# Transformer layer: routed two-expert feed-forward before and after multi-head attention

A Trainium2 kernel in raw Bass, and a series of changes to it. Each change is traced through the code, then its result is given.

The kernel is written as one program per engine, and every engine walks the same list `order` of stages, acting on those it owns. Each stage gets a plan position in `master`, computed from constants such as `PASS_AT`, `PART_AT` and the lags, so positions fix each engine's program order. For a feed-forward item, tokens are normalised into `xs_rows`, scattered by expert into `x_sorted`, loaded transposed into `x_t`, multiplied with split fp16 weights, stored to `y_sorted` and gathered back into `x_of(b)` with an accumulating DMA. Attention for each batch starts with `stats`, `rstd` and `norm` on the gathered rows and runs in four head groups. Counting semaphores such as `gathered`, `stats_done` and `xn_ready` order the engines.

## The inputs

The reference program's inputs, by name, type and shape:

~~~text
L0_attn_x: float32 [8, 512, 256]
L0_attn_rms_w: float32 [256]
L0_attn_Wq: float32 [256, 256]
L0_attn_Wk: float32 [256, 256]
L0_attn_Wv: float32 [256, 256]
L0_attn_Wo: float32 [256, 256]
L0_ffn_gate_w: float32 [2, 256]
L0_ffn_w_gate: float32 [2, 1024, 256]
L0_ffn_w_up: float32 [2, 1024, 256]
L0_ffn_w_down: float32 [2, 256, 1024]
~~~

## The kernel

This version passes the check below. Parts that the changes do not touch are left out, as marked.

~~~python
from contextlib import ExitStack
import concourse.bass as bass
from concourse import mybir
F32 = mybir.dt.float32
F32R = mybir.dt.float32r
BF16 = mybir.dt.bfloat16
F16 = mybir.dt.float16
I32 = mybir.dt.int32
ALU = mybir.AluOpType
ACT = mybir.ActivationFunctionType
AX = mybir.AxisListType
P = 128
B, S, D = 8, 512, 256
E, FF = 2, 1024
H = 16
HD = D // H
T = S // P
KB = D // P
FB = FF // P
EPS = 1e-5
HUGE = 3e38
QPART = [0, 1, 0, 1]
KPART = [0, 0, 1, 1]
ROWS = HD * len(QPART)
MAX_ROWS = 2
MAX_AT_ROW = ROWS + 1
VW = 2 * HD + 1
HALVES = 2
HH = H // HALVES
GROUPS = 4
HG = H // GROUPS
PAIRS = HG // 2
ATTN_EXP = 5
MAX_SCALE = 2.0**15
TWO_SCALES = 2.0**113 * (1 + 0x7800 / 2**23)
WQ, WK, WV, WO = 0, D, 2 * D, 3 * D
QF = FB // 2
WE = 2 * 2 * KB * FF
DE = 2 * FB * D
XSCALE = 2.0**11
XW = D + 16
H_SCALE = 2.0**-54
PASSES = [[("first", 0)], [("first", 1)], [("first", 2), ("first", 3)], [("first", 4), ("first", 5)], [("second", 0)],
          [("second", 1)], [("first", 6)], [("first", 7), ("second", 2)], [("second", 3), ("second", 4)],
          [("second", 5)], [("second", 6)], [("second", 7)]]
ITEMS = [(n, i, what, b) for n, batches in enumerate(PASSES) for i, (what, b) in enumerate(batches)]
ITEM_OF = {(what, b): k for k, (n, i, what, b) in enumerate(ITEMS)}
SLOTS = [T * len(batches) + 1 for batches in PASSES]
ITEM_AT, SLOT_AT = [0], [0]
for batches, slots in zip(PASSES, SLOTS):
    ITEM_AT.append(ITEM_AT[-1] + len(batches))
    SLOT_AT.append(SLOT_AT[-1] + slots)
UNITS = [(n, s, q) for n, slots in enumerate(SLOTS) for s in range(slots) for q in range(2)]
MAX_SLOTS = max(SLOTS)
PLACES = MAX_SLOTS * P
MAX_COUNT = 2**10
XBUFS = 6
ROUTES = 4
ONES_UNIT = 8
SPARE = [u for u, (n, s, q) in enumerate(UNITS) if q == 1 and n in (0, 1, len(PASSES) - 1)]
LAST_EARLY = max(u for u in SPARE if UNITS[u][0] < 2)
FIRST_LATE = min(u for u in SPARE if UNITS[u][0] >= 2)
S_FILLS = [[(0, 3, 0)], [(1, 3, 0)], [(0, 0, 0), (0, 2, 128)], [(1, 0, 0), (1, 2, 128)], [(0, 1, 0), (1, 1, 256)]]
ST_FILLS = [[(0, 0, 0)], [(1, 0, 0)], [(0, 1, 0), (0, 3, 384)], [(1, 1, 0), (1, 3, 384)], [(0, 2, 0), (1, 2, 256)]]
KINDS = len(S_FILLS)
FILLS = KINDS * PAIRS
PARTS = B * GROUPS
PROJ = [("q", 0), ("k", 0), ("v", 0), ("v", 1), ("q", 1), ("k", 1)]
NP = len(PROJ)
GU_PIECES, DOWN_PIECES = 8, 4
PIECES = GU_PIECES + DOWN_PIECES + KB
UNIT_POINTS = 6
SLOT_POINTS = 2 * UNIT_POINTS
PASS_AT = [SLOT_POINTS * at for at in SLOT_AT[:4]] + [336, 396, 462, 522, 630, 738, 798, 865]
PART_AT = 115
PART_POINTS = 21
FILL_POINTS = PART_POINTS / 10
LEAD = 33
PAIR_LAG = 9
NORM_AT = [-40, -39.5, -38.5, -36, -34, -32.4]
RESIDUAL_AT = -33
PROJ_AT = [-30.7, -28.2, -25.7, -23.2, -20.7, -18.2]
STORE_LAG = 1.0
QK_IN_AT = [-22, -16, -14, -14]
MAX_PARTS_AT = 21.5
ROW_MAX_AT = 24
SOFTMAX_AT = 31
PV_LAG = 3
ROW_MIN_LAG = 0.0
HID_LAG = 0.0
TANH_LAG = 0.0
EXP_LAG = 0.0
COEF_LAG = 1.0
GATHER_LAG = 8
UPDATE_LAG = 16
OUT_AT = [122, 123.5, 125.5, 127.5]
ROUTE_STEPS = [("l_stats", 0, 0.0), ("l_stats", 1, 0.5), ("l_rstd", 0, 1.5), ("l_norm", 0, 4.0),
               ("l_split", 0, 6.0), ("l_dlogit", 0, 6.0), ("l_low", 0, 8.5), ("l_exp", 0, 10.5), ("l_prefix", 0, 11.0),
               ("l_pos", 0, 11.2), ("l_coef", 0, 13.0), ("l_scatter", 0, 14.5), ("l_load", 0, 19.0)]
START_AT = {("l_stats", 0): -60, ("l_stats", 1): -59.9, ("l_rstd", 0): -59.8, ("l_norm", 0): -59.7,
            ("l_split", 0): -59.6, ("l_dlogit", 0): -57.5, ("l_low", 0): -56.5, ("l_exp", 0): -56.4, ("l_prefix", 0): -55.9,
            ("l_pos", 0): -55.8, ("l_coef", 0): -55.7, ("l_scatter", 0): -55, ("l_load", 0): -54}
MAX_AT = [-59, -58, -57, -56, -55, -54, -53, -52, -51.2, -51, -46.8, -46.6]
SCALE_AT = [-50.5, 3.9, 23]
SPLIT_AT = [-50, -49, -48, -47, -46, 1.2, 2.2, 4, 5, 7, 13, 15, 26, 28]
def part_at(p, point):
    return PART_AT + PART_POINTS * p + point
def master():
    plan = []
    def put(at, *stage):
        plan.append((at, len(plan), stage))
# ... lines 112 to 120 left out
        put(p + 1 + TANH_LAG, "tanh", u)
        put(p + 3 + HID_LAG, "hid", u)
        put(p + 5.5, "h_split", u)
        if q:
            put(p + 11.3, "y_out", u // 2)
            put(p + 12.3, "y_store", u // 2)
    for k, (n, i, what, b) in enumerate(ITEMS):
        end = PASS_AT[n] + SLOT_POINTS * SLOTS[n] + 5.2 * i
        put(end + GATHER_LAG, "y_gather", k)
        put(end + UPDATE_LAG, "x_update", k)
        at = PASS_AT[n] - LEAD - PAIR_LAG * (len(PASSES[n]) - 1 - i)
        if what == "second":
            at = max(at, part_at(GROUPS * b, OUT_AT[3] + 1))
        elif b >= 2:
            put(at - 8, "x_load", b)
        for stage, part, off in ROUTE_STEPS:
            if stage == "l_load":
                if i == len(PASSES[n]) - 1:
                    put(START_AT[stage, part] if n == 0 else at + off, stage, n)
# ... lines 140 to 177 left out
    def __init__(self, eng, sem):
        self.eng, self.sem, self.n = eng, sem, 0
    def __call__(self, ins):
        self.n += 1
        ins.then_inc(self.sem, 1)
        self.eng.wait_ge(self.sem, self.n)
def macaron(nc, x, rms_w, gate_w, w_gate, w_up, w_down, w_attn, out):
    with ExitStack() as ctx:
        def sb(name, shape, dt):
            return ctx.enter_context(nc.sbuf_tensor(name, shape, dt))
        def bank(name):
            return ctx.enter_context(nc.psum_tensor(name, [P, S], F32))
        def sem(name):
            return ctx.enter_context(nc.semaphore(name))
        def sems(name, n):
            return [sem(f"{name}{i}") for i in range(n)]
        w16 = sb("w16", [P, E * WE], F16)
        wd16 = sb("wd16", [P, E * DE], F16)
        wa_hi = sb("wa_hi", [P, KB, 4 * D], F32R)
        wa_lo = sb("wa_lo", [P, KB, 4 * D], F32R)
        x_buf = [sb(f"x_buf{n}", [P, T, D], F32) for n in range(XBUFS)]
        o_buf = sb("o_buf", [P, T, D], F32)
        xn_f = sb("xn_f", [P, T, D], F32)
        xs_rows = sb("xs_rows", [P, T, XW], F32)
        xs = xs_rows[:, :, 0:D].bitcast(F16).rearrange("p i (a d) -> p i a d", a=2)
        xs_coef = xs_rows[:, :, D:D + 1]
        x_t = [sb(f"x_t{n}", [P, 2 * KB * PLACES], F16) for n in range(2)]
        ys = [sb(f"ys{n}", [P, D], F32) for n in range(2)]
        zeros = sb("zeros", [P, XW], F32)
        xt_hi = sb("xt_hi", [P, KB, S], F32R)
        xt_lo = sb("xt_lo", [P, KB, S], F32R)
        hid = sb("hid", [P, 2, S], F32)
        h_hi = sb("h_hi", [P, 2, S], F16)
        h_lo = sb("h_lo", [P, 2, S], BF16)
        qt = sb("qt", [P, H, S], F16)
        kt = sb("kt", [P, H, S], F16)
        v_parts = [sb(f"v_parts{n}", [P, T, H, VW], F16) for n in range(2)]
        area = sb("area", [P, 11 * S], F32)
        xn = area[:, 0:T * D].rearrange("p (i d) -> p i d", i=T)
        qk_parts = area[:, 2 * S:4 * S].bitcast(F16).rearrange("p (c r n) -> p c r n", c=2, r=2)
        p_f32 = area[:, 4 * S:7 * S].rearrange("p (r n) -> p r n", r=3)
        p_f16 = area[:, 7 * S:11 * S].bitcast(F16).rearrange("p (k r n) -> p k r n", k=2, r=4)
        p_hi, p_lo = p_f16[:, 0], p_f16[:, 1]
        ident = sb("ident", [P, P], F32)
# ... lines 222 to 269 left out
        g_scale = sb("g_scale", [P, 1], F32)
        y_inv = sb("y_inv", [P, 1], F32)
        s_scale = sb("s_scale", [P, 1], F32)
        ps_g, ps_u, ps_y = bank("ps_g"), bank("ps_u"), bank("ps_y")
        ps_w = [bank(f"ps_w{n}") for n in range(3)]
        ps_v = [bank(f"ps_v{n}") for n in range(2)]
        ps_o = [v[:, 0:2 * T * VW].rearrange("p (h i c) -> p h i c", h=2, i=T) for v in ps_v]
        qk_scratch = nc.dram_tensor("qk_scratch", [2 * HALVES, 2, HH, HD, S], F16, kind="Internal").ap()
        max_scratch = nc.dram_tensor("max_scratch", [GROUPS, MAX_ROWS * HG * T, P], F16, kind="Internal").ap()
        x_sorted = [nc.dram_tensor(f"x_sorted{n}", [PLACES, XW], F32, kind="Internal").ap() for n in range(2)]
        y_sorted = [nc.dram_tensor(f"y_sorted{n}", [PLACES, D], F32, kind="Internal").ap() for n in range(2)]
        w_in = sems("w_in", PIECES)
        small_in, x_in, x_out = sem("small_in"), sems("x_in", B), sems("x_out", B)
        max_saved, max_in = sem("max_saved"), sem("max_in")
        qk_saved, qk_loaded = sems("qk_saved", HALVES), sems("qk_loaded", GROUPS)
        zeroed, scattered, xt_loaded = sems("zeroed", 2), sem("scattered"), sem("xt_loaded")
        y_saved, gathered = sems("y_saved", 2), sems("gathered", 2)
        const_ready, ones_ready, diff_ready = sem("const_ready"), sem("ones_ready"), sem("diff_ready")
        zero_ready, v_ones_ready = sem("zero_ready"), sem("v_ones_ready")
# ... lines 289 to 291 left out
        w_hi_done, w_ready = sem("w_hi_done"), sem("w_ready")
        l_stats, l_rstd, l_xn, l_hi, l_lo = sem("l_stats"), sem("l_rstd"), sem("l_xn"), sem("l_hi"), sem("l_lo")
        l_dlogit, l_exp, l_prefix, l_pos = sem("l_dlogit"), sem("l_exp"), sem("l_prefix"), sem("l_pos")
        stats_done, rstd_done, res_scale_done = sem("stats_done"), sem("rstd_done"), sem("res_scale_done")
        xn_ready = sem("xn_ready")
        t_done, xt_hi_done, xt_lo_done = sem("t_done"), sem("xt_hi_done"), sem("xt_lo_done")
        g_done, u_done, tanh_done = sem("g_done"), sem("u_done"), sem("tanh_done")
        gated, h_done = sem("gated"), sem("h_done")
        h_hi_done, h_lo_done = sem("h_hi_done"), sem("h_lo_done")
        down_done, y_copied = sem("down_done"), sem("y_copied")
        l_coef, coef_loaded, coef_done, y_inv_done = sem("l_coef"), sems("coef_loaded", 2), sem("coef_done"), sem("y_inv_done")
        proj_done, part1_done, part2_done = sem("proj_done"), sem("part1_done"), sem("part2_done")
        min_done = sem("min_done")
        s_done, max_done, max_parts_done, mt_done, max_rows_done = (
            sem("s_done"), sem("max_done"), sem("max_parts_done"), sem("mt_done"), sem("max_rows_done"))
        st_done, exp_done, pv_done = sem("st_done"), sem("exp_done"), sem("pv_done")
        s_scale_done = sem("s_scale_done")
        lo_done, lo_pool_done = sem("lo_done"), sem("lo_pool_done")
        o_summed, o_normed, wo_done, x_c_ready = sem("o_summed"), sem("o_normed"), sem("wo_done"), sem("x_c_ready")
        dve_link, pool_link = sem("dve_link"), sem("pool_link")
        def flat(ap):
            return ap.rearrange("p a b -> p (a b)")
        def w_at(kind, part, kb, f):
            return ((kind * 2 + part) * KB + kb) * FF + f
        def wd_at(part, f):
            return (part * FB + f) * D
# ... lines 318 to 338 left out
        halves = (range(T // 2), range(T // 2, T))
        def x_of(b):
            return x_buf[b % XBUFS]
        sets = {st[1:3]: n for n, st in enumerate([st for st in order if st[0] == "transpose" and st[3] == 0])}
# ... lines 343 to 355 left out
        def lo_of(f):
            if f % KINDS == KINDS - 1:
                return lo_pool_done, f // KINDS + 1
            return lo_done, f - f // KINDS + 1
        def y_stores(n, parity):
            return 16 * ((SLOT_AT[n + 1] + 1 - parity) // 2)
        def gate_bank(u):
            return ps_v[0] if u in SPARE else ps_g
        def up_bank(u):
            return ps_v[1] if u in SPARE else ps_u
        def bank_user(u):
            same = [v for v in range(max(u - 2, 0), u) if (v in SPARE) == (u in SPARE)]
            return same[-1] if same else None
        def x_t_of(n):
            return x_t[n % 2][:, 0:2 * KB * P * SLOTS[n]].rearrange("p (c t) -> p c t", c=2 * KB)
        block = ctx.enter_context(nc.Block())
        @block.sync
        def _(sp):
            def batch_view(ap, b):
                return ap[b].rearrange("(i p) d -> p i d", p=P)
            sp.dma_start(x_of(0)[:], batch_view(x, 0)).then_inc(x_in[0], 16)
            sp.dma_start(o_buf[:, 0:E, :], gate_w.partition_broadcast(P)).then_inc(small_in, 16)
            sp.dma_start(rms_col[:], rms_w).then_inc(small_in, 16)
            def zero(n, blocks):
                for i in blocks:
                    sp.dma_start(x_sorted[n][i * P:(i + 1) * P, :], zeros[:]).then_inc(zeroed[n], 16)
            for w in range(PIECES):
                sp.dma_start(stage[w], raw[w]).then_inc(w_in[w], 16)
                if w == GU_PIECES // 2 - 1:
                    sp.wait_ge(zero_ready, 1)
                    zero(0, range(SLOTS[0]))
                elif w == GU_PIECES + DOWN_PIECES - 1:
                    sp.dma_start(x_of(1)[:], batch_view(x, 1)).then_inc(x_in[1], 16)
            for st in order:
                what = st[0]
                if what == "x_load":
                    b = st[1]
                    if b >= XBUFS:
                        sp.wait_ge(x_out[b - XBUFS], 16)
                    elif b >= 3:
                        sp.wait_ge(w_ready, PIECES)
                    sp.dma_start(x_of(b)[:], batch_view(x, b)).then_inc(x_in[b], 16)
                elif what == "l_load":
                    n = st[1]
                    sp.wait_ge(scattered, 64 * ITEM_AT[n + 1])
                    if n >= 2:
                        sp.wait_ge(u_done, 2 * SLOT_AT[n - 1])
                    sp.dma_start_transpose(x_t_of(n), x_sorted[n % 2][0:P * SLOTS[n], 0:D].bitcast(F16)).then_inc(xt_loaded, 16)
                    if n >= 2:
                        sp.wait_ge(coef_done, n - 1)
                    sp.dma_start(coef_in[n % 2][:, 0:SLOTS[n]].unsqueeze(2), x_sorted[n % 2][
                        0:P * SLOTS[n], D:D + 1].rearrange("(s p) c -> p s c", p=P),
                        allow_slow_non_contiguous=True).then_inc(coef_loaded[n % 2], 16)
                    if n == 0:
                        zero(1, range(MAX_SLOTS))
                        zero(0, range(SLOTS[0], MAX_SLOTS))
                elif what == "x_update" and ITEMS[st[1]][2] == "second":
                    k = st[1]
                    b = ITEMS[k][3]
                    sp.wait_ge(gathered[k % 2], 64 * (k // 2 + 1))
                    sp.dma_start(batch_view(out, b), x_of(b)[:]).then_inc(x_out[b], 16)
                elif what == "qk_store" and PROJ[st[2]][0] != "v":
                    b, m = st[1:]
                    kind, g = PROJ[m]
                    c = "qk".index(kind)
                    sp.wait_ge(part2_done, NP * b + m + 1)
                    sp.dma_start(qk_scratch[2 * g + c].rearrange("r h d t -> (h d) r t"),
                                 qk_parts[:, c]).then_inc(qk_saved[g], 16)
                elif what == "qk_in":
                    p = st[1]
                    b, r = p // GROUPS, p % GROUPS
                    g = r * HALVES // GROUPS
                    sp.wait_ge(qk_saved[g], 32 * (b + 1))
                    if b == 0:
                        sp.wait_ge(ones_ready, 1)
                    else:
                        sp.wait_ge(st_done, FILLS * (p - GROUPS + 1))
                    to = slice(HG * r, HG * r + HG)
                    of = slice(HG * r - HH * g, HG * r - HH * g + HG)
# ... lines 435 to 440 left out
                elif what == "row_max":
                    p = st[1]
                    g = p % GROUPS
                    heads = slice(HG * g, HG * g + HG)
                    sp.wait_ge(max_rows_done, p + 1)
                    sp.dma_start(max_scratch[g], max_rows[:]).then_inc(max_saved, 16)
                    sp.wait_ge(max_saved, 16 * (p + 1))
                    sp.dma_start(qt[MAX_AT_ROW:MAX_AT_ROW + MAX_ROWS, heads].rearrange("r h t -> r (h t)"),
                                 max_scratch[g].rearrange("(r n) s -> r (n s)", r=MAX_ROWS)).then_inc(max_in, 16)
            for b in range(B):
                sp.wait_ge(x_out[b], 16)
        @block.gpsimd
        def _(pool):
            link = Links(pool, pool_link)
            pool.memset(zeros[:], 0.0).then_inc(zero_ready, 1)
            pool.memset(xs_rows[:, :, D:], 0.0)
            link(pool.memset(ident[:], 0.0))
            link(pool.affine_select(out=ident[:], in_=ident[:], compare_op=ALU.not_equal, fill=1.0,
                                    base=0, pattern=[[-1, P]], channel_multiplier=1))
            link(pool.memset(ones[:], 1.0))
            link(pool.affine_select(out=upper[:], in_=ones[:], compare_op=ALU.is_ge, fill=0.0,
                                    base=-1, pattern=[[1, P]], channel_multiplier=-1))
            for n in range(2):
                link(pool.iota(from_top_i[:], pattern=[[-P, T]], base=P * (T * (n + 1) + 1) - 1, channel_multiplier=-1))
                link(pool.tensor_copy(from_top[n][:], from_top_i[:]))
# ... lines 466 to 476 left out
            for st in order:
# ... lines 478 to 488 left out
                elif what == "l_low":
                    n = st[1]
                    pool.wait_ge(l_hi, n + 1)
                    pool.tensor_tensor(xs[:, :, 1, :], xn_f[:], xs[:, :, 0, :], ALU.subtract).then_inc(l_lo, 1)
                elif what == "l_scatter":
                    n = st[1]
                    pool.wait_ge(l_pos, n + 1)
                    pool.wait_ge(l_lo, n + 1)
                    pool.wait_ge(l_coef, n + 1)
                    p = ITEMS[n][0]
                    if p == 0:
                        pool.wait_ge(zeroed[0], 16 * SLOTS[0])
                    elif p < 3:
                        pool.wait_ge(zeroed[p % 2], 16 * MAX_SLOTS)
                    if p >= 2:
                        pool.wait_ge(xt_loaded, 16 * (p - 1))
                    for i in range(T):
                        pool.indirect_dma_start(
                            x_sorted[p % 2], bass.IndirectOffsetOnAxis(ap=place[n % ROUTES][:, i:i + 1], axis=0),
                            xs_rows[:, i, :], None).then_inc(scattered, 16)
                elif what == "coef":
                    n = st[1]
                    pool.wait_ge(coef_loaded[n % 2], 16 * (n // 2 + 1))
                    if n == 0:
                        pool.wait_ge(y_inv_done, 1)
                    elif n >= 2:
                        pool.wait_ge(y_copied, SLOT_AT[n - 1])
                    pool.tensor_scalar(coef[n % 2][:, 0:SLOTS[n]], coef_in[n % 2][:, 0:SLOTS[n]], y_inv[:], None,
                                       ALU.mult).then_inc(coef_done, 1)
                elif what == "y_gather":
                    n = st[1]
                    p = ITEMS[n][0]
                    for parity in range(2):
                        pool.wait_ge(y_saved[parity], y_stores(p, parity))
                    if n >= 2:
                        pool.wait_ge(gathered[n % 2], 64 * (n // 2))
                    b = ITEMS[n][3]
                    for i in range(T):
                        pool.indirect_dma_start(
                            x_of(b)[:, i, :], None, y_sorted[p % 2][0:P * SLOTS[p], :],
                            bass.IndirectOffsetOnAxis(ap=place[n % ROUTES][:, i:i + 1], axis=0), compute_op=ALU.add
                        ).then_inc(gathered[n % 2], 16)
                elif what == "rstd":
                    b = st[1]
                    pool.wait_ge(stats_done, b + 1)
                    mean, var = mean_var[:, :, 0], mean_var[:, :, 1]
                    pool.tensor_scalar(tmp_pool[:, 1, :], var, 1.0 + EPS, EPS * EPS, ALU.mult, ALU.add)
                    pool.tensor_scalar(tmp_pool[:, 0, :], var, EPS, None, ALU.add)
                    link(pool.tensor_scalar(minus_mean[:], mean, -1.0, None, ALU.mult))
                    link(pool.tensor_tensor(scales[:, 1], tmp_pool[:, 1], minus_half[:], ALU.pow))
                    pool.tensor_tensor(shifts[:, 1], scales[:, 1], minus_mean[:], ALU.mult).then_inc(rstd_done, 1)
                    link(pool.tensor_tensor(scales[:, 0], tmp_pool[:, 0], minus_half[:], ALU.pow))
                    pool.tensor_tensor(shifts[:, 0], scales[:, 0], minus_mean[:], ALU.mult)
                    pool.tensor_scalar(res_scale[:], scales[:, 0], 1.0, None,
                                       ALU.add).then_inc(res_scale_done, 1)
                elif what == "ones":
                    pool.wait_ge(w_ready, GU_PIECES)
                    pool.wait_ge(h_lo_done, 2 * ONES_UNIT + 2)
                    pool.memset(qt[ROWS:ROWS + 1].bitcast(F32), 0.0)
# ... lines 548 to 561 left out
        def _(act):
            for st in order:
                what, ps = st[0], bank_of.get(st)
                if what == "w_max" and st[1] >= GU_PIECES:
                    w = st[1]
                    act.wait_ge(w_in[w], 16)
                    if w > GU_PIECES:
                        act.wait_ge(w_sum_done, w - GU_PIECES)
                    act.activation(flat(hid[:]), stage[w], ACT.Abs,
                                   accum_out=w_max[:, w:w + 1]).then_inc(w_sum_done, 1)
# ... lines 572 to 594 left out
                elif what == "l_split":
                    n = st[1]
                    act.wait_ge(l_xn, n + 1)
                    if n:
                        act.wait_ge(scattered, 64 * n)
                    act.activation(xs[:, :, 0, :], xn_f[:], ACT.Copy).then_inc(l_hi, 1)
                elif what == "l_exp":
                    n = st[1]
                    act.wait_ge(l_dlogit, n + 1)
                    act.activation(e_abs[:], neg_abs[:], ACT.Exp, scale=1.0 / XSCALE).then_inc(l_exp, 1)
                elif what == "tanh":
                    u = st[1]
                    act.wait_ge(g_done, u + 1)
                    if u == 0:
                        act.wait_ge(w_scale_done, 1)
                        act.wait_ge(w_sum_done, DOWN_PIECES)
                    if u >= 2:
                        act.wait_ge(h_lo_done, 2 * u - 2)
                    act.activation(hid[:, u % 2, :], gate_bank(u)[:], ACT.Tanh, scale=g_scale[:]).then_inc(tanh_done, 1)
                elif what == "h_split":
                    u = st[1]
                    act.wait_ge(h_done, u + 1)
                    if u >= 2:
                        act.wait_ge(down_done, u - 1)
                    act.activation(h_hi[:, u % 2], hid[:, u % 2, :], ACT.Copy).then_inc(h_hi_done, 1)
                elif what == "y_out":
                    g = st[1]
                    act.wait_ge(down_done, 2 * g + 2)
                    if g >= 2:
                        act.wait_ge(y_saved[g % 2], 16 * (g // 2))
                    n, s, _ = UNITS[2 * g]
                    act.wait_ge(coef_done, n + 1)
                    act.activation(ys[g % 2][:], ps_y[:, 0:D], ACT.Copy, scale=coef[n % 2][:, s:s + 1]).then_inc(y_copied, 1)
                elif what == "y_store":
                    g = st[1]
                    n, s, _ = UNITS[2 * g]
                    act.wait_ge(y_copied, g + 1)
                    if s == 0 and n >= 2:
                        for parity in range(min(ITEM_AT[n - 1], 2)):
                            act.wait_ge(gathered[parity], 64 * ((ITEM_AT[n - 1] + 1 - parity) // 2))
                    act.dma_start(y_sorted[n % 2][s * P:(s + 1) * P, :], ys[g % 2][:]).then_inc(y_saved[g % 2], 16)
                elif what == "norm":
                    b = st[1]
# ... lines 638 to 640 left out
                    else:
                        act.wait_ge(w_ready, GU_PIECES + DOWN_PIECES)
                    for i in range(T):
                        ins = act.activation(xn[:, i, :], x_of(b)[:, i, :], ACT.Identity,
# ... lines 645 to 654 left out
                elif what == "proj":
# ... lines 656 to 658 left out
                    if kind == "v":
                        if b == 0:
                            act.wait_ge(v_ones_ready, 2)
                        if b >= 2:
                            act.wait_ge(pv_done, GROUPS * FILLS * (b - 1))
                        act.activation(v_parts[b % 2][:, 2 * g:2 * g + 2, :, 0:HD],
                                       ps[:].rearrange("p (i h d) -> p i h d", i=2, h=H),
# ... lines 666 to 692 left out
        def _(dve):
# ... lines 694 to 697 left out
            for st in order:
                what, ps = st[0], bank_of.get(st)
                if what == "w_max" and st[1] < GU_PIECES:
# ... lines 701 to 703 left out
                    if w == GU_PIECES - 1:
                        link(ins)
                        dve.tensor_reduce(w_max1[:, 0:1], w_max[:, 0:GU_PIECES], AX.X, ALU.max).then_inc(w_max_done, 1)
                elif what == "w_scale":
                    k = st[1]
                    if k == 1:
                        dve.wait_ge(w_sum_done, DOWN_PIECES)
                        dve.tensor_reduce(w_max1[:, 1:2], w_max[:, GU_PIECES:], AX.X, ALU.max).then_inc(w_max_done, 1)
                    elif k == 2:
                        dve.scalar_tensor_tensor(out=rms_abs[:], in0=rms_col[:], scalar=-1.0, in1=rms_col[:],
# ... lines 714 to 739 left out
                    else:
                        ins.then_inc(w_scale_done, 1)
                        dve.wait_ge(w_scale_done, k + 1)
                        if k == 1:
                            dve.tensor_scalar(y_inv[:], y_inv[:], w_scale[:, 1, 1:2], None, ALU.mult).then_inc(y_inv_done, 1)
                        else:
                            dve.tensor_scalar(s_scale[:], w_scale[:, 2, 1:2], w_scale[:, 2, 1:2], -1.0 / 16.0,
# ... lines 747 to 778 left out
                elif what == "l_dlogit":
# ... lines 780 to 793 left out
                    dve.scalar_tensor_tensor(out=neg_abs[:], in0=dlogit[:], scalar=-1.0, in1=dlogit[:],
                                             op0=ALU.mult, op1=ALU.min).then_inc(l_dlogit, 1)
                elif what == "l_pos":
                    n = st[1]
# ... lines 798 to 801 left out
                    if n >= ROUTES:
                        dve.wait_ge(gathered[n % 2], 64 * ((n - ROUTES) // 2 + 1))
                    p, i = ITEMS[n][0:2]
                    ins = dve.tensor_tensor(place[r][:], high_place[:], ps[:, 0:T], ALU.add)
# ... lines 806 to 808 left out
                elif what == "l_coef":
# ... lines 810 to 813 left out
                    link(dve.tensor_scalar(prob[:], e_abs[:], 1.0, None, ALU.add))
                    dve.reciprocal(xs_coef, prob[:].unsqueeze(2)).then_inc(l_coef, 1)
                elif what == "hid":
                    u = st[1]
                    h = hid[:, u % 2, :]
                    dve.wait_ge(tanh_done, u + 1)
                    dve.scalar_tensor_tensor(out=h, in0=h, scalar=1.0, in1=gate_bank(u)[:], op0=ALU.add,
                                             op1=ALU.mult).then_inc(gated, 1)
                    dve.wait_ge(gated, u + 1)
                    dve.wait_ge(u_done, u + 1)
                    dve.scalar_tensor_tensor(out=h, in0=h, scalar=H_SCALE, in1=up_bank(u)[:], op0=ALU.mult,
                                             op1=ALU.mult).then_inc(h_done, 1)
                elif what == "stats":
                    b, part = st[1:]
                    if part == 0:
                        k = ITEM_OF["first", b]
                        dve.wait_ge(gathered[k % 2], 64 * (k // 2 + 1))
                    for i in halves[part]:
                        ins = dve.bn_stats(bn6[:, i, :], x_of(b)[:, i, :])
                    if part:
                        link(ins)
                        for i in range(T):
                            ins = dve.bn_aggr(mean_var[:, i, :], bn6[:, i, :])
                        ins.then_inc(stats_done, 1)
                elif what == "residual":
                    b = st[1]
                    dve.wait_ge(xn_ready, b + 1)
                    dve.wait_ge(res_scale_done, b + 1)
                    for i in range(T):
                        ins = dve.tensor_scalar(x_of(b)[:, i, :], x_of(b)[:, i, :], res_scale[:, i:i + 1],
                                                shifts[:, 0, i:i + 1], ALU.mult, ALU.add)
                    link(ins)
# ... lines 846 to 870 left out
                elif what == "row_min":
# ... lines 872 to 885 left out
                    if f == FILLS - 1:
                        dve.wait_ge(max_done, FILLS * p + f)
                        dve.tensor_reduce(row_min[:, p % 2, :, 0, 2], row_min[:, p % 2, :, 1:, 0], AX.X,
                                          ALU.min).then_inc(min_done, 1)
                elif what == "max_parts":
                    p = st[1]
# ... lines 892 to 921 left out
                elif what == "out_proj":
                    b, g = st[1:]
                    dve.wait_ge(wo_done, 2 * b + g + 1)
                    dve.tensor_tensor(flat(x_of(b)[:, 2 * g:2 * g + 2, :]), ps[:],
                                      flat(x_of(b)[:, 2 * g:2 * g + 2, :]), ALU.add).then_inc(x_c_ready, 1)
        @block.tensor
        def _(pe):
            def three(out_ap, a, b, first, last, check=True):
                n = len(a)
                for i in range(n):
                    (a_hi, a_lo), (b_hi, b_lo) = a[i], b[i]
                    for j, (l, r) in enumerate(((a_hi, b_hi), (a_hi, b_lo), (a_lo, b_hi))):
                        ins = pe.matmul(out_ap, l, r, start=first and i == 0 and j == 0,
                                        stop=last and i == n - 1 and j == 2, skip_group_check=not check)
                return ins
            count, expert = {}, {}
            def gate_up(u, kind, part, kb, f):
                n, s, _ = UNITS[u]
                at = w_at(kind, part, kb, f * P)
                if s in (0, SLOTS[n] - 1):
                    at += WE * (s > 0)
                    return w16[:, at:at + P]
                return w16[:, bass.ds(expert[n, s] + at, P)]
            def down(u, part, f):
                n, s, _ = UNITS[u]
                at = wd_at(part, f)
                if s in (0, SLOTS[n] - 1):
                    at += DE * (s > 0)
                    return wd16[:, at:at + D]
                return wd16[:, bass.ds(expert[n, s] // 2 + at, D)]
            for st in order:
# ... lines 953 to 979 left out
                elif what in ("gate", "up"):
# ... lines 981 to 985 left out
                    if kb == 0:
                        if u == 0:
                            pe.wait_ge(w_ready, KB * (kind + 1))
                        elif u == 2:
                            pe.wait_ge(w_ready, GU_PIECES)
                        if s == 0 and q == 0 and what == "gate":
                            pe.wait_ge(xt_loaded, 16 * (n + 1))
                            pe.wait_ge(l_pos, ITEM_AT[n + 1])
                        if bank_user(u) is not None:
# ... lines 995 to 1008 left out
                elif what == "down":
                    u, part = st[1:]
                    n, s, q = UNITS[u]
                    if part == 0:
                        if u < 3:
                            pe.wait_ge(w_ready, GU_PIECES + (1, 2, DOWN_PIECES)[u])
                        if q == 0 and u:
                            pe.wait_ge(y_copied, u // 2)
                    pe.wait_ge(h_lo_done, 2 * u + 1 + part)
                    for f in (2 * part, 2 * part + 1):
# ... lines 1019 to 1025 left out
                    if part:
                        ins.then_inc(down_done, 1)
                elif what == "transpose":
                    b, kind, kb = st[1:]
                    if kb == 0:
                        if kind == "o":
                            pe.wait_ge(o_normed, GROUPS * PAIRS * (b + 1))
                        else:
                            pe.wait_ge(xn_ready, b + 1)
# ... lines 1035 to 1057 left out
                elif what == "scores":
                    p, f = st[1:]
                    if f == 0:
                        pe.wait_ge(qk_loaded[p % GROUPS], 128 * (p // GROUPS + 1))
                    for n, (hh, i, at) in enumerate(S_FILLS[f % KINDS]):
                        h = HG * (p % GROUPS) + 2 * (f // KINDS) + hh
# ... lines 1064 to 1119 left out
def kernel(L0_attn_x, L0_attn_rms_w, L0_attn_Wq, L0_attn_Wk, L0_attn_Wv, L0_attn_Wo, L0_ffn_gate_w,
# ... lines 1121 to 1124 left out
    def rows(w):
        w = np.asarray(w)
        w = w.reshape(*w.shape[:-2], w.shape[-2] // P, P, w.shape[-1])
        return np.ascontiguousarray(np.moveaxis(w, -2, 0))
# ... lines 1129 to 1139 left out
    args = [nc.dram_tensor(n, a.shape, mybir.dt.from_np(a.dtype), kind="ExternalInput").ap()
            for n, a in arrays.items()]
    args.append(nc.dram_tensor("out", (B, S, D), F32, kind="ExternalOutput").ap())
# ... lines 1143 to 1146 left out
~~~

## The check

Each version is built for the chip and then run in the instruction-level simulator with its race detector on. The run must end, and the outputs must be finite and agree with the reference within bounds. A version can fail by a data race (a PSUM bank conflict among them), a semaphore race, a deadlock, NaN or inf, wrong values, a read of memory that it has not written, or a refusal by the build. The simulator fills memory that was never written with NaN and refuses most reads of bytes that still belong to an earlier tile.

## Change 1, to the kernel above

This one passes the check and is taken as given; a later change starts from it.

~~~diff
--- before.py
+++ after.py
@@ -203,6 +203,7 @@
         xs_coef = xs_rows[:, :, D:D + 1]
         x_t = [sb(f"x_t{n}", [P, 2 * KB * PLACES], F16) for n in range(2)]
         ys = [sb(f"ys{n}", [P, D], F32) for n in range(2)]
+        yt = [sb(f"yt{n}", [P, T, D], F32) for n in range(2)]
         zeros = sb("zeros", [P, XW], F32)
         xt_hi = sb("xt_hi", [P, KB, S], F32R)
         xt_lo = sb("xt_lo", [P, KB, S], F32R)
@@ -298,7 +299,7 @@
         g_done, u_done, tanh_done = sem("g_done"), sem("u_done"), sem("tanh_done")
         gated, h_done = sem("gated"), sem("h_done")
         h_hi_done, h_lo_done = sem("h_hi_done"), sem("h_lo_done")
-        down_done, y_copied = sem("down_done"), sem("y_copied")
+        down_done, y_copied, x_updated = sem("down_done"), sem("y_copied"), sem("x_updated")
         l_coef, coef_loaded, coef_done, y_inv_done = sem("l_coef"), sems("coef_loaded", 2), sem("coef_done"), sem("y_inv_done")
         proj_done, part1_done, part2_done = sem("proj_done"), sem("part1_done"), sem("part2_done")
         min_done = sem("min_done")
@@ -412,7 +413,7 @@
                 elif what == "x_update" and ITEMS[st[1]][2] == "second":
                     k = st[1]
                     b = ITEMS[k][3]
-                    sp.wait_ge(gathered[k % 2], 64 * (k // 2 + 1))
+                    sp.wait_ge(x_updated, k + 1)
                     sp.dma_start(batch_view(out, b), x_of(b)[:]).then_inc(x_out[b], 16)
                 elif what == "qk_store" and PROJ[st[2]][0] != "v":
                     b, m = st[1:]
@@ -506,6 +507,11 @@
                         pool.indirect_dma_start(
                             x_sorted[p % 2], bass.IndirectOffsetOnAxis(ap=place[n % ROUTES][:, i:i + 1], axis=0),
                             xs_rows[:, i, :], None).then_inc(scattered, 16)
+                elif what == "x_update":
+                    n = st[1]
+                    b = ITEMS[n][3]
+                    pool.wait_ge(gathered[n % 2], 64 * (n // 2 + 1))
+                    pool.tensor_tensor(x_of(b)[:], yt[n % 2][:], x_of(b)[:], ALU.add).then_inc(x_updated, 1)
                 elif what == "coef":
                     n = st[1]
                     pool.wait_ge(coef_loaded[n % 2], 16 * (n // 2 + 1))
@@ -521,12 +527,11 @@
                     for parity in range(2):
                         pool.wait_ge(y_saved[parity], y_stores(p, parity))
                     if n >= 2:
-                        pool.wait_ge(gathered[n % 2], 64 * (n // 2))
-                    b = ITEMS[n][3]
+                        pool.wait_ge(x_updated, n - 1)
                     for i in range(T):
                         pool.indirect_dma_start(
-                            x_of(b)[:, i, :], None, y_sorted[p % 2][0:P * SLOTS[p], :],
-                            bass.IndirectOffsetOnAxis(ap=place[n % ROUTES][:, i:i + 1], axis=0), compute_op=ALU.add
+                            yt[n % 2][:, i, :], None, y_sorted[p % 2][0:P * SLOTS[p], :],
+                            bass.IndirectOffsetOnAxis(ap=place[n % ROUTES][:, i:i + 1], axis=0)
                         ).then_inc(gathered[n % 2], 16)
                 elif what == "rstd":
                     b = st[1]
@@ -826,8 +831,7 @@
                 elif what == "stats":
                     b, part = st[1:]
                     if part == 0:
-                        k = ITEM_OF["first", b]
-                        dve.wait_ge(gathered[k % 2], 64 * (k // 2 + 1))
+                        dve.wait_ge(x_updated, ITEM_OF["first", b] + 1)
                     for i in halves[part]:
                         ins = dve.bn_stats(bn6[:, i, :], x_of(b)[:, i, :])
                     if part:
~~~

## Change 2, to the kernel above

~~~diff
--- before.py
+++ after.py
@@ -38,7 +38,7 @@
 WE = 2 * 2 * KB * FF
 DE = 2 * FB * D
 XSCALE = 2.0**11
-XW = D + 16
+XW = 2 * D + 32
 H_SCALE = 2.0**-54
 PASSES = [[("first", 0)], [("first", 1)], [("first", 2), ("first", 3)], [("first", 4), ("first", 5)], [("second", 0)],
           [("second", 1)], [("first", 6)], [("first", 7), ("second", 2)], [("second", 3), ("second", 4)],
@@ -198,12 +198,12 @@
         x_buf = [sb(f"x_buf{n}", [P, T, D], F32) for n in range(XBUFS)]
         o_buf = sb("o_buf", [P, T, D], F32)
         xn_f = sb("xn_f", [P, T, D], F32)
-        xs_rows = sb("xs_rows", [P, T, XW], F32)
-        xs = xs_rows[:, :, 0:D].bitcast(F16).rearrange("p i (a d) -> p i a d", a=2)
-        xs_coef = xs_rows[:, :, D:D + 1]
+        xs_rows = sb("xs_rows", [P, T, XW], F16)
+        xs = xs_rows[:, :, 0:2 * D].rearrange("p i (a d) -> p i a d", a=2)
+        xs_coef = xs_rows[:, :, 2 * D:2 * D + 2].bitcast(F32)
         x_t = [sb(f"x_t{n}", [P, 2 * KB * PLACES], F16) for n in range(2)]
         ys = [sb(f"ys{n}", [P, D], F32) for n in range(2)]
-        zeros = sb("zeros", [P, XW], F32)
+        zeros = sb("zeros", [P, XW], F16)
         xt_hi = sb("xt_hi", [P, KB, S], F32R)
         xt_lo = sb("xt_lo", [P, KB, S], F32R)
         hid = sb("hid", [P, 2, S], F32)
@@ -276,7 +276,7 @@
         ps_o = [v[:, 0:2 * T * VW].rearrange("p (h i c) -> p h i c", h=2, i=T) for v in ps_v]
         qk_scratch = nc.dram_tensor("qk_scratch", [2 * HALVES, 2, HH, HD, S], F16, kind="Internal").ap()
         max_scratch = nc.dram_tensor("max_scratch", [GROUPS, MAX_ROWS * HG * T, P], F16, kind="Internal").ap()
-        x_sorted = [nc.dram_tensor(f"x_sorted{n}", [PLACES, XW], F32, kind="Internal").ap() for n in range(2)]
+        x_sorted = [nc.dram_tensor(f"x_sorted{n}", [PLACES, XW], F16, kind="Internal").ap() for n in range(2)]
         y_sorted = [nc.dram_tensor(f"y_sorted{n}", [PLACES, D], F32, kind="Internal").ap() for n in range(2)]
         w_in = sems("w_in", PIECES)
         small_in, x_in, x_out = sem("small_in"), sems("x_in", B), sems("x_out", B)
@@ -400,11 +400,11 @@
                     sp.wait_ge(scattered, 64 * ITEM_AT[n + 1])
                     if n >= 2:
                         sp.wait_ge(u_done, 2 * SLOT_AT[n - 1])
-                    sp.dma_start_transpose(x_t_of(n), x_sorted[n % 2][0:P * SLOTS[n], 0:D].bitcast(F16)).then_inc(xt_loaded, 16)
+                    sp.dma_start_transpose(x_t_of(n), x_sorted[n % 2][0:P * SLOTS[n], 0:2 * D]).then_inc(xt_loaded, 16)
                     if n >= 2:
                         sp.wait_ge(coef_done, n - 1)
                     sp.dma_start(coef_in[n % 2][:, 0:SLOTS[n]].unsqueeze(2), x_sorted[n % 2][
-                        0:P * SLOTS[n], D:D + 1].rearrange("(s p) c -> p s c", p=P),
+                        0:P * SLOTS[n], 2 * D:2 * D + 2].bitcast(F32).rearrange("(s p) c -> p s c", p=P),
                         allow_slow_non_contiguous=True).then_inc(coef_loaded[n % 2], 16)
                     if n == 0:
                         zero(1, range(MAX_SLOTS))
@@ -453,7 +453,7 @@
         def _(pool):
             link = Links(pool, pool_link)
             pool.memset(zeros[:], 0.0).then_inc(zero_ready, 1)
-            pool.memset(xs_rows[:, :, D:], 0.0)
+            pool.memset(xs_rows[:, :, 2 * D:], 0.0)
             link(pool.memset(ident[:], 0.0))
             link(pool.affine_select(out=ident[:], in_=ident[:], compare_op=ALU.not_equal, fill=1.0,
                                     base=0, pattern=[[-1, P]], channel_multiplier=1))
~~~

The change declares `xs_rows`, `zeros` and `x_sorted` as F16 with `XW` counted in F16 elements, and reads the coefficient through an F32 bitcast. Two things are to be checked: whether `xs_coef` and the `coef_in` load address the same four bytes of each row, and whether every slice of these tensors keeps its former byte range, including the transpose source and the `memset` tail.

`xs_coef` is `xs_rows[:, :, 2 * D:2 * D + 2]`, F16 columns 512 and 513, which are bytes 1024 to 1027 of a row. The `coef_in` load takes the same two columns of `x_sorted`, so both address the same word.

A row is 544 F16, 1088 bytes, as 272 F32 were. The transpose source `0:2 * D` is bytes 0 to 1023, and the `memset` from `2 * D` clears bytes 1024 to 1087. Every byte range is kept.

What changes is the type under which the row is read. `dve.reciprocal(xs_coef, ...)` writes 1 / (1 + e), with e = exp(-|dlogit| / XSCALE) between 0 and 1, so the F32 lies between 0.5 and 1. Its upper half is 0x3F00 to 0x3F80, finite as F16, but its lower half is free mantissa bits, and 2046 of the 65536 patterns are F16 NaN. `l_scatter` reads `xs_rows[:, i, :]` as F16, 128 such halves per DMA, about four of them NaN. A chip's copy moves bytes and would not be harmed; the simulator finds NaN in `xs_rows`.

Verdict: it produces NaN or inf.

Result: the version produced NaN or inf.

~~~text
NonfiniteError: xs_rows has 5 nan elements, 0.007180606617647059%
~~~

## Change 3, to the kernel above

~~~diff
--- before.py
+++ after.py
@@ -68,12 +68,13 @@
 PROJ = [("q", 0), ("k", 0), ("v", 0), ("v", 1), ("q", 1), ("k", 1)]
 NP = len(PROJ)
 GU_PIECES, DOWN_PIECES = 8, 4
+SUM_PIECES = list(range(GU_PIECES, GU_PIECES + DOWN_PIECES))
 PIECES = GU_PIECES + DOWN_PIECES + KB
 UNIT_POINTS = 6
 SLOT_POINTS = 2 * UNIT_POINTS
 PASS_AT = [SLOT_POINTS * at for at in SLOT_AT[:4]] + [336, 396, 462, 522, 630, 738, 798, 865]
-PART_AT = 115
-PART_POINTS = 21
+PART_AT = 97
+PART_POINTS = 21.3
 FILL_POINTS = PART_POINTS / 10
 LEAD = 33
 PAIR_LAG = 9
@@ -82,6 +83,11 @@
 PROJ_AT = [-30.7, -28.2, -25.7, -23.2, -20.7, -18.2]
 STORE_LAG = 1.0
 QK_IN_AT = [-22, -16, -14, -14]
+NORM0_AT = [-20, -19.8, -19.4, -18.4, -17, -16]
+RESIDUAL0_AT = -13
+PROJ0_AT = [-15.2, -13.7, -12.2, -10.7, -9.2, -7.7]
+QK_IN0_AT = -12
+AT_ONCE = (0, 2)
 MAX_PARTS_AT = 21.5
 ROW_MAX_AT = 24
 SOFTMAX_AT = 31
~~~

The change lowers `PART_AT` to 97, raises `PART_POINTS` to 21.3 and adds several constants. Two things are to be checked: whether each batch's `stats`, `rstd` and `norm` still follow, in every engine's program order, the stages that its `gathered` count needs, and whether `ps_v` still passes between `SPARE` units and attention parts without a cycle of waits.

Item 0 has `end` = 60, so its `y_gather` stands at 68. The `NORM_AT` offsets of batch 0 now give 97 - 40 = 57 up to 97 - 32.4 = 64.6, where 115 gave 75 to 82.6. `stats` and `rstd` of batch 0 therefore come before that gather.

On `dve`, `stats` waits for `gathered[0]` to reach 64, the four increments of 16 from the DMAs of `y_gather` 0. Those are issued by `pool`, which meets `rstd` first and parks at `pool.wait_ge(stats_done, b + 1)`, value 1. `stats_done` is 0, since `dve` raises it only behind its `gathered` wait. Each engine waits for the other. Without `rstd` no normalised rows follow, and `tensor` parks at `pe.wait_ge(xn_ready, b + 1)`. Batch 2 has the same fault, 227.4 to 235 against a gather at 236, but lies later in the plan.

`SPARE` units up to `LAST_EARLY` = 19 use `ps_v`. Attention's own use of those banks needs the transposes of batch 0, which `tensor` never passes, so that handover is not reached.

Verdict: it deadlocks.

Result: the version deadlocked.

~~~text
DeadlockException: Deadlock detected!
simulate(): machine quiescent with 61 timeline(s) still parked — deadlock:
  core 0 I-11359: parked on DeviceAcquire { device: Engine { engine: PE, component: WAIT_STAGE }, role: OTHER, parts: DeviceParts { mask: 65535, mode: 0 } }
  core 0 I-11359: parked on SemWait { wait: SyncWait { sync_type: semaphore, id: 172, ant_name: Some("xn_ready"), wait_mode: sem_ge_imm, wait_value: Some(1), wait_reg: None }, receive_overhead_ns: 29 }
  core 0 I-11360: parked on DeviceAcquire { device: Engine { engine: PE, component: WAIT_STAGE }, role: OTHER, parts: DeviceParts { mask: 65535, mode: 0 } }
  core 0 I-11361: parked on DeviceAcquire { device: Engine { engine: PE, component: WAIT_STAGE }, role: OTHER, parts: DeviceParts { mask: 65535, mode: 0 } }
[cut]
~~~

## Change 4, on top of change 1

~~~diff
--- before.py
+++ after.py
@@ -127,7 +127,10 @@
     for k, (n, i, what, b) in enumerate(ITEMS):
         end = PASS_AT[n] + SLOT_POINTS * SLOTS[n] + 5.2 * i
         put(end + GATHER_LAG, "y_gather", k)
-        put(end + UPDATE_LAG, "x_update", k)
+        at = end + UPDATE_LAG
+        if what == "first":
+            at = min(at, part_at(GROUPS * b, NORM_AT[0]) - 1)
+        put(at, "x_update", k)
         at = PASS_AT[n] - LEAD - PAIR_LAG * (len(PASSES[n]) - 1 - i)
         if what == "second":
             at = max(at, part_at(GROUPS * b, OUT_AT[3] + 1))
~~~

The change caps the plan position of each "first" item's `x_update` at one point before its batch's `part_at(GROUPS * b, NORM_AT[0])`. Two things are to be checked: whether every moved `x_update` still comes after its own `y_gather` in `pool` program order, and whether `x_update` stages still run in item order, so that each `x_updated` count names the intended item.

`y_gather` is placed at `end + 8` and `x_update` at `end + 16`. The cap is 115 + 84b - 40 - 1 = 74 + 84b. Item 0 (`end` 60) moves from 76 to 74, behind its gather at 68. Item 2 (batch 2, `end` 228) moves from 244 to 242, behind 236. The other first items, at 136, 249.2, 352, 357.2, 538 and 646, lie below their caps. The moved add still waits for the full 64 that its own item adds to `gathered`, from four DMAs that `pool` has already issued, so it needs no later work of another engine. The next line sets `at` anew from `PASS_AT`.

In item order the updates stand at 74, 136, 242, 249.2, 352, 357.2, 412, 472, 538, 646, 651.2, 754, 759.2, 814, 874 and 941, strictly rising. The Trainium skill (PSUM — Partial Sum Buffer) calls GpSimd's queue strict FIFO, so a count of k + 1 means items 0 to k. `y_gather` n waits for n - 1, which covers item n - 2, the former user of `yt[n % 2]`; the closest such pairs are 352 before 404 and 754 before 806.

Verdict: it passes the check.

Result: the version passed the check.
